# Row-picking prologue: one-hot work shared between VectorE and ScalarE, double-buffered broadcast ids, pad zeroing moved to ScalarE, picked features reversed

A Trainium2 kernel in raw Bass, reviewed for correctness before it was run.

## The reference

~~~python
import numpy as np
import jax
import jax.numpy as jnp
def _softmax(x, axis=-1):
    return jax.nn.softmax(x, axis=axis)
def _gelu(x):
    return jax.nn.gelu(x, approximate=True)
def _silu(x):
    return jax.nn.silu(x)
def _sigmoid(x):
    return jax.nn.sigmoid(x)
def _layernorm(x, axis=-1, eps=1e-05):
    m = jnp.mean(x, axis=axis, keepdims=True)
    v = jnp.var(x, axis=axis, keepdims=True)
    return (x - m) / jnp.sqrt(v + eps)
def _scatter_add(tgt, idx, src, axis=0):
    return tgt.at[idx].add(src)
def _segment_sum(src, seg, n):
    return jax.ops.segment_sum(src, seg, n)
kernel_name = 'mk_dlrm_tower_d1_rec_r8_4334e6'
def setup_inputs(seed: int=0):
    np.random.seed(seed)
    _w = jnp.asarray
    def _rec_inputs():
        import jax
        import jax.numpy as jnp
        _tk = jax.random.key(seed)
        dense_ctx = jax.random.normal(jax.random.fold_in(_tk, 190), (512, 16), jnp.float32)
        ids = jnp.stack([jax.random.randint(jax.random.fold_in(_tk, 200 + f), (512,), 0, v, jnp.int32) for f, v in enumerate([125000, 12500, 12500, 1250, 12500, 1000, 12500, 1250, 1250, 12500, 1000, 12500, 1000, 1250, 12500, 1250, 1250, 1250, 1250, 12500, 1250, 1250, 1250, 1000, 1000, 1000, 1250])], axis=1)
        tbl_0 = 0.05 * jax.random.normal(jax.random.fold_in(_tk, 500 + 0), (125000, 128), jnp.float32)
        tbl_1 = 0.05 * jax.random.normal(jax.random.fold_in(_tk, 500 + 1), (12500, 128), jnp.float32)
        tbl_2 = 0.05 * jax.random.normal(jax.random.fold_in(_tk, 500 + 2), (12500, 128), jnp.float32)
        tbl_3 = 0.05 * jax.random.normal(jax.random.fold_in(_tk, 500 + 3), (1250, 128), jnp.float32)
        tbl_4 = 0.05 * jax.random.normal(jax.random.fold_in(_tk, 500 + 4), (12500, 128), jnp.float32)
        tbl_5 = 0.05 * jax.random.normal(jax.random.fold_in(_tk, 500 + 5), (1000, 128), jnp.float32)
        tbl_6 = 0.05 * jax.random.normal(jax.random.fold_in(_tk, 500 + 6), (12500, 128), jnp.float32)
        tbl_7 = 0.05 * jax.random.normal(jax.random.fold_in(_tk, 500 + 7), (1250, 128), jnp.float32)
        tbl_8 = 0.05 * jax.random.normal(jax.random.fold_in(_tk, 500 + 8), (1250, 128), jnp.float32)
        tbl_9 = 0.05 * jax.random.normal(jax.random.fold_in(_tk, 500 + 9), (12500, 128), jnp.float32)
        tbl_10 = 0.05 * jax.random.normal(jax.random.fold_in(_tk, 500 + 10), (1000, 128), jnp.float32)
        tbl_11 = 0.05 * jax.random.normal(jax.random.fold_in(_tk, 500 + 11), (12500, 128), jnp.float32)
        tbl_12 = 0.05 * jax.random.normal(jax.random.fold_in(_tk, 500 + 12), (1000, 128), jnp.float32)
        tbl_13 = 0.05 * jax.random.normal(jax.random.fold_in(_tk, 500 + 13), (1250, 128), jnp.float32)
        tbl_14 = 0.05 * jax.random.normal(jax.random.fold_in(_tk, 500 + 14), (12500, 128), jnp.float32)
        tbl_15 = 0.05 * jax.random.normal(jax.random.fold_in(_tk, 500 + 15), (1250, 128), jnp.float32)
        tbl_16 = 0.05 * jax.random.normal(jax.random.fold_in(_tk, 500 + 16), (1250, 128), jnp.float32)
        tbl_17 = 0.05 * jax.random.normal(jax.random.fold_in(_tk, 500 + 17), (1250, 128), jnp.float32)
        tbl_18 = 0.05 * jax.random.normal(jax.random.fold_in(_tk, 500 + 18), (1250, 128), jnp.float32)
        tbl_19 = 0.05 * jax.random.normal(jax.random.fold_in(_tk, 500 + 19), (12500, 128), jnp.float32)
        tbl_20 = 0.05 * jax.random.normal(jax.random.fold_in(_tk, 500 + 20), (1250, 128), jnp.float32)
        tbl_21 = 0.05 * jax.random.normal(jax.random.fold_in(_tk, 500 + 21), (1250, 128), jnp.float32)
        tbl_22 = 0.05 * jax.random.normal(jax.random.fold_in(_tk, 500 + 22), (1250, 128), jnp.float32)
        tbl_23 = 0.05 * jax.random.normal(jax.random.fold_in(_tk, 500 + 23), (1000, 128), jnp.float32)
        tbl_24 = 0.05 * jax.random.normal(jax.random.fold_in(_tk, 500 + 24), (1000, 128), jnp.float32)
        tbl_25 = 0.05 * jax.random.normal(jax.random.fold_in(_tk, 500 + 25), (1000, 128), jnp.float32)
        tbl_26 = 0.05 * jax.random.normal(jax.random.fold_in(_tk, 500 + 26), (1250, 128), jnp.float32)
        _rk = jax.random.fold_in(_tk, 7)
        W_top1 = 0.0521996 * jax.random.normal(jax.random.fold_in(_tk, 801), (367, 512), jnp.float32)
        W_top2 = 0.0441942 * jax.random.normal(jax.random.fold_in(_tk, 802), (512, 256), jnp.float32)
        W_top3 = 0.0625 * jax.random.normal(jax.random.fold_in(_tk, 803), (256, 1), jnp.float32)
        b_top1 = jnp.zeros((512,), jnp.float32)
        b_top2 = jnp.zeros((256,), jnp.float32)
        return (dense_ctx, ids, tbl_0, tbl_1, tbl_2, tbl_3, tbl_4, tbl_5, tbl_6, tbl_7, tbl_8, tbl_9, tbl_10, tbl_11, tbl_12, tbl_13, tbl_14, tbl_15, tbl_16, tbl_17, tbl_18, tbl_19, tbl_20, tbl_21, tbl_22, tbl_23, tbl_24, tbl_25, tbl_26, W_top1, b_top1, W_top2, b_top2, W_top3)
    dense_ctx, ids, tbl_0, tbl_1, tbl_2, tbl_3, tbl_4, tbl_5, tbl_6, tbl_7, tbl_8, tbl_9, tbl_10, tbl_11, tbl_12, tbl_13, tbl_14, tbl_15, tbl_16, tbl_17, tbl_18, tbl_19, tbl_20, tbl_21, tbl_22, tbl_23, tbl_24, tbl_25, tbl_26, W_top1, b_top1, W_top2, b_top2, W_top3 = _rec_inputs()
    def _L0_rec_setup():
        import jax, jax.numpy as jnp
        import numpy as np
        NUM_FEATURES = 27
        EMBED_DIM = 128
        BATCH = 4096
        key = jax.random.key(seed)
        inputs = jax.random.normal(key, (BATCH, NUM_FEATURES, EMBED_DIM), dtype=jnp.float32)
        return {'inputs': inputs}
    _L0_rec_all = _L0_rec_setup()
    _L0_rec_in = {k: v for k, v in _L0_rec_all.items() if k in ()}
    del _L0_rec_all
    return {'dense_ctx': dense_ctx, 'ids': ids, 'tbl_0': tbl_0, 'tbl_1': tbl_1, 'tbl_2': tbl_2, 'tbl_3': tbl_3, 'tbl_4': tbl_4, 'tbl_5': tbl_5, 'tbl_6': tbl_6, 'tbl_7': tbl_7, 'tbl_8': tbl_8, 'tbl_9': tbl_9, 'tbl_10': tbl_10, 'tbl_11': tbl_11, 'tbl_12': tbl_12, 'tbl_13': tbl_13, 'tbl_14': tbl_14, 'tbl_15': tbl_15, 'tbl_16': tbl_16, 'tbl_17': tbl_17, 'tbl_18': tbl_18, 'tbl_19': tbl_19, 'tbl_20': tbl_20, 'tbl_21': tbl_21, 'tbl_22': tbl_22, 'tbl_23': tbl_23, 'tbl_24': tbl_24, 'tbl_25': tbl_25, 'tbl_26': tbl_26, 'W_top1': W_top1, 'b_top1': b_top1, 'W_top2': W_top2, 'b_top2': b_top2, 'W_top3': W_top3}
def reference(dense_ctx, ids, tbl_0, tbl_1, tbl_2, tbl_3, tbl_4, tbl_5, tbl_6, tbl_7, tbl_8, tbl_9, tbl_10, tbl_11, tbl_12, tbl_13, tbl_14, tbl_15, tbl_16, tbl_17, tbl_18, tbl_19, tbl_20, tbl_21, tbl_22, tbl_23, tbl_24, tbl_25, tbl_26, W_top1, b_top1, W_top2, b_top2, W_top3):
    import jax
    import jax.numpy as jnp
    def _L0_rec_ref(inputs):
        import jax, jax.numpy as jnp
        import numpy as np
        NUM_FEATURES = 27
        EMBED_DIM = 128
        BATCH = 4096
        interactions = jnp.einsum('bnd,bmd->bnm', inputs, inputs)
        n = inputs.shape[1]
        i, j = jnp.triu_indices(n, k=1)
        return interactions[:, i, j]
    e = jnp.stack([tbl_0[ids[:, 0]], tbl_1[ids[:, 1]], tbl_2[ids[:, 2]], tbl_3[ids[:, 3]], tbl_4[ids[:, 4]], tbl_5[ids[:, 5]], tbl_6[ids[:, 6]], tbl_7[ids[:, 7]], tbl_8[ids[:, 8]], tbl_9[ids[:, 9]], tbl_10[ids[:, 10]], tbl_11[ids[:, 11]], tbl_12[ids[:, 12]], tbl_13[ids[:, 13]], tbl_14[ids[:, 14]], tbl_15[ids[:, 15]], tbl_16[ids[:, 16]], tbl_17[ids[:, 17]], tbl_18[ids[:, 18]], tbl_19[ids[:, 19]], tbl_20[ids[:, 20]], tbl_21[ids[:, 21]], tbl_22[ids[:, 22]], tbl_23[ids[:, 23]], tbl_24[ids[:, 24]], tbl_25[ids[:, 25]], tbl_26[ids[:, 26]]], axis=1)
    z = _L0_rec_ref(e)
    z = z.reshape(z.shape[0], -1)
    h = jnp.concatenate([z, dense_ctx], axis=1)
    h = jnp.maximum(h @ W_top1 + b_top1, 0.0)
    h = jnp.maximum(h @ W_top2 + b_top2, 0.0)
    y = h @ W_top3
    return y
_drawn_inputs = setup_inputs
def setup_inputs(seed=0):
    import zlib
    import numpy as np
    out = dict(_drawn_inputs(seed))
    spreads = {'b_top1': (0.0, 0.1), 'b_top2': (0.0, 0.1)}
    factors = {}
    for name, (base, spread) in spreads.items():
        noise = np.random.default_rng([zlib.crc32(name.encode()), seed]).standard_normal(out[name].shape)
        drawn = base * np.exp(spread * noise) if base else spread * noise
        out[name] = jnp.asarray(drawn.astype(out[name].dtype))
    for name, factor in factors.items():
        out[name] = (out[name] * factor).astype(out[name].dtype)
    return out
~~~

## The kernel before

This version passed the check below.

~~~python
import concourse.bass as bass
from concourse import mybir
from contextlib import ExitStack
def dlrm_tower(nc, dense_rows, ids, picked_ids, gathered_tables, picked_tables,
               w1_chunks, b1_cols, w2, b2_cols, w3_cols, out):
    fp32 = mybir.dt.float32
    bf16 = mybir.dt.bfloat16
    fp16 = mybir.dt.float16
    i32 = mybir.dt.int32
    ALU = mybir.AluOpType
    ACT = mybir.ActivationFunctionType
    P = 128
    B, FG = ids.shape
    FP = picked_ids.shape[0]
    F = FG + FP
    D = gathered_tables[0].shape[1]
    T = B // P
    S = 4
    G = P // S
    Q = 32
    QUADS = [list(range(f, min(f + 4, FG))) for f in range(0, FG, 4)]
    NQ = len(QUADS)
    GB = 4
    GU = 2 * GB
    U = G // GU
    J = F - 1
    W = (J - TAIL) // 2
    DN = dense_rows.shape[0]
    BLOCK_ROWS = [W * W, W * W, W * W, J * TAIL]
    ROWS = BLOCK_ROWS[:3] + [BLOCK_ROWS[3] + DN]
    NC = len(ROWS)
    N1 = w2.shape[0] // P
    N2 = w2.shape[1] // P
    ORDER = [0, 2, 1, 3]
    V = 125
    CH = [t.shape[0] // V for t in picked_tables]
    CM = max(CH)
    BUFS = 2
    ctx = ExitStack()
    with ctx:
        def sb(name, shape, dt=fp32):
            return ctx.enter_context(nc.sbuf_tensor(name, shape, dt))
        def pb(name, shape, dt=fp32):
            return ctx.enter_context(nc.psum_tensor(name, shape, dt))
        def sem(name):
            return ctx.enter_context(nc.semaphore(name))
        ids_sb = sb("ids_sb", [P, T, FG], i32)
        pick_ids = sb("pick_ids", [V, FP, B], i32)
        pick_half = sb("pick_half", [V, 2, B], fp16)
        row_int = sb("row_int", [V, 2, CM], i32)
        row_no = sb("row_no", [V, 2, CM])
        table = sb("table", [V, 2, CM, D])
        parts = sb("parts", [V, BUFS, 2, CM, D], mybir.dt.float32r)
        hot = sb("hot", [V, BUFS, CM, B], mybir.dt.float32r)
        ident = sb("ident", [P, P])
        rows = sb("rows", [P, 2, FG, D])
        ET = sb("ET", [P, T, G, S, Q])
        gram = sb("gram", [P, 2, J, G])
        zT = sb("zT", [P, T, NC, P])
        w1_sb = sb("w1_sb", [P, NC, N1 * P])
        w2_sb = sb("w2_sb", [P, N1, N2 * P])
        w3_sb = sb("w3_sb", [P, N2])
        b1_sb = sb("b1_sb", [P, N1])
        b2_sb = sb("b2_sb", [P, N2])
        h1 = sb("h1", [P, N1, P])
        h2 = sb("h2", [P, N2, P])
        y_sb = sb("y_sb", [1, B])
        psT = pb("psT", [P, 2, 4, P])
        psG = pb("psG", [P, 2, 2, 512])
        psH = pb("psH", [P, 2, 4, P])
        psY = psH[0:1, 0, 3, :]
        def h1_psum(t, n):
            return psG[:, n // 2, n % 2, 0:P] if t == T - 1 else psH[:, n // 2, n % 2, :]
        psP = psG[:, :, 0, :]
        blocks = nc.dram_tensor("pair_blocks", (T, 2, P, W * G), fp32, kind="Internal").ap()
        tail = nc.dram_tensor("pair_tail", (T, P, TAIL * G), fp32, kind="Internal").ap()
        ids_in = sem("ids_in")
        ident_zero = sem("ident_zero")
        ident_ready = sem("ident_ready")
        pad_zero = sem("pad_zero")
        gram_zero = sem("gram_zero")
        w1_in = sem("w1_in")
        w2_in = sem("w2_in")
        small_in = sem("small_in")
        dense_in = sem("dense_in")
        gathered = [[sem(f"gathered_{t}_{q}") for q in range(NQ)] for t in range(T)]
        pick_ids_in = [sem(f"pick_ids_in_{k}") for k in range(FP)]
        row_int_ready = sem("row_int_ready")
        row_no_ready = sem("row_no_ready")
        table_in = [sem(f"table_in_{k}") for k in range(FP)]
        half_ready = sem("half_ready")
        hot_ready = sem("hot_ready")
        high_ready = sem("high_ready")
        rest_ready = sem("rest_ready")
        middle_ready = sem("middle_ready")
        low_ready = sem("low_ready")
        filled = sem("filled")
        picked = sem("picked")
        picked_out = sem("picked_out")
        et_dve = sem("et_dve")
        et_act = sem("et_act")
        multiplied = sem("multiplied")
        gram_dve = sem("gram_dve")
        gram_act = sem("gram_act")
        blocks_out = [sem(f"blocks_out_{t}") for t in range(T)]
        tail_out = [sem(f"tail_out_{t}") for t in range(T)]
        chunk_in = [[sem(f"chunk_in_{t}_{c}") for c in range(NC)] for t in range(T)]
        l1_done = sem("l1_done")
        l2_done = sem("l2_done")
        l3_done = sem("l3_done")
        h1_dve = sem("h1_dve")
        h1_act = sem("h1_act")
        h2_dve = sem("h2_dve")
        h2_act = sem("h2_act")
        y_ready = sem("y_ready")
        out_done = sem("out_done")
        BY_DVE = [n >= NQ and n % 2 == 0 for n in range(T * NQ)]
        def wait_copied(eng, n):
            if sum(BY_DVE[:n]):
                eng.wait_ge(et_dve, sum(BY_DVE[:n]))
            if n - sum(BY_DVE[:n]):
                eng.wait_ge(et_act, n - sum(BY_DVE[:n]))
        def quad_views(n):
            fs = QUADS[n % NQ]
            return (ET[:, n // NQ, :, :, fs[0]:fs[-1] + 1],
                    psT[:, n % 2, 0:len(fs), :].rearrange("d f (s g) -> d g s f", s=S))
        def unit_views(m, s):
            t, u = divmod(m, U)
            src = psG[Q * s:Q * s + J, m % 2, :, 0:GB * S * J].rearrange(
                "i b (g c) -> i b g c", c=S * J)[:, :, :, J * s:J * (s + 1)]
            dst = gram[Q * s:Q * s + J, t % 2, :, GU * u:GU * (u + 1)].rearrange("i j (b g) -> i b g j", g=GB)
            return dst, src
        steps = []
        for t in range(T):
            for u in range(U):
                steps.append(("unit", U * t + u))
                if t < T - 1 and u >= 1:
                    steps.append(("quad", NQ * (t + 1) + u - 1))
            if t < T - 1:
                rest = [("quad", NQ * (t + 1) + q) for q in range(U - 1, NQ)]
                layers = [("layer1", t - 1), ("layer2", t - 1), ("layer3", t - 1)] if t >= 1 else []
                for x in range(max(len(rest), len(layers))):
                    steps += layers[x:x + 1] + rest[x:x + 1]
        steps += [("layer1", T - 2), ("layer2", T - 2), ("chunk", 0), ("chunk", 1), ("layer3", T - 2),
                  ("chunk", 2), ("chunk", 3), ("relu1", T - 1), ("layer2", T - 1), ("layer3", T - 1)]
        block = ctx.enter_context(nc.Block())
        @block.sync
        def _(sp):
            sp.dma_start(ids_sb[:, :, :], ids.rearrange("(t p) f -> p t f", p=P)).then_inc(ids_in, 16)
            for k in range(FP):
                if k >= 1:
                    sp.dma_start(pick_ids[:, k, :], picked_ids[k].partition_broadcast(V)).then_inc(pick_ids_in[k], 16)
                if k >= 2:
                    sp.wait_ge(low_ready, k - 1)
                sp.dma_start(table[:, k % 2, 0:CH[k], :],
                             picked_tables[k].rearrange("(p c) d -> p c d", c=CH[k])).then_inc(table_in[k], 16)
            sp.dma_start(w1_sb[:, :, :], w1_chunks).then_inc(w1_in, 16)
            sp.dma_start(zT[BLOCK_ROWS[3]:ROWS[3], :, 3, :],
                         dense_rows.rearrange("k (t p) -> k t p", p=P)).then_inc(dense_in, 16)
            sp.dma_start(w2_sb[:, :, :], w2.rearrange("(k p) n -> p k n", p=P)).then_inc(w2_in, 16)
            sp.dma_start(b1_sb[:, :], b1_cols).then_inc(small_in, 16)
            sp.dma_start(b2_sb[:, :], b2_cols).then_inc(small_in, 16)
            sp.dma_start(w3_sb[:, :], w3_cols).then_inc(small_in, 16)
            def read_rows(t, c, block, i0, ni, w):
                src = block.rearrange("(s i) (j g) -> s i j g", s=S, g=G)[:, i0:i0 + ni, :, :].rearrange(
                    "s i j g -> (i j) s g")
                sp.dma_start(zT[0:ni * w, t, c, :].rearrange("r (s g) -> r s g", s=S), src
                             ).then_inc(chunk_in[t][c], 16)
            for t in range(T):
                sp.wait_ge(gram_dve, U * (t + 1))
                sp.wait_ge(gram_act, U * (t + 1))
                sp.dma_start(blocks[t].rearrange("b p c -> p b c"),
                             gram[:, t % 2, 0:2 * W, :].rearrange("p (b j) g -> p b (j g)", b=2)
                             ).then_inc(blocks_out[t], 16)
                sp.dma_start(tail[t], gram[:, t % 2, 2 * W:J, :].rearrange("p j g -> p (j g)")
                             ).then_inc(tail_out[t], 16)
                sp.wait_ge(blocks_out[t], 16)
                read_rows(t, 0, blocks[t, 0], 0, W, W)
                read_rows(t, 1, blocks[t, 1], 0, W, W)
                read_rows(t, 2, blocks[t, 1], W, W, W)
                sp.wait_ge(tail_out[t], 16)
                read_rows(t, 3, tail[t], 0, J, TAIL)
            sp.wait_ge(y_ready, T)
            sp.dma_start(out.rearrange("b o -> o b"), y_sb[:, :]).then_inc(out_done, 16)
            sp.wait_ge(out_done, 16)
        @block.gpsimd
        def _(pool):
            pool.memset(ident[:, :], 0.0).then_inc(ident_zero, 1)
            pool.wait_ge(ident_zero, 1)
            pool.affine_select(out=ident[:, :], in_=ident[:, :], compare_op=ALU.not_equal, fill=1.0, base=0,
                               pattern=[[-1, P]], channel_multiplier=1).then_inc(ident_ready, 1)
            pool.iota(row_int[:, 0, :], pattern=[[1, CM]], base=0, channel_multiplier=min(CH)).then_inc(row_int_ready, 1)
            pool.iota(row_int[:, 1, :], pattern=[[1, CM]], base=0, channel_multiplier=max(CH)).then_inc(row_int_ready, 1)
            pool.wait_ge(ids_in, 16)
            for t in range(T):
                if t >= 2:
                    pool.wait_ge(filled, NQ * (t - 1))
                for q in range(NQ):
                    for f in QUADS[q]:
                        pool.indirect_dma_start(
                            out=rows[:, t % 2, f, :], out_offset=None, in_=gathered_tables[f],
                            in_offset=bass.IndirectOffsetOnAxis(ap=ids_sb[:, t, f:f + 1], axis=0),
                        ).then_inc(gathered[t][q], 16)
        @block.tensor
        def _(pe):
            def transposes(n):
                t, q = divmod(n, NQ)
                pe.wait_ge(gathered[t][q], 16 * len(QUADS[q]))
                if n >= 2:
                    wait_copied(pe, n - 1)
                for x, f in enumerate(QUADS[q]):
                    last = pe.transpose(psT[:, n % 2, x, :], rows[:, t % 2, f, :], ident[:, :])
                last.then_inc(filled, 1)
            def pick(k):
                if k >= 2:
                    pe.wait_ge(picked_out, k - 1)
                for x, ready in enumerate((high_ready, low_ready)):
                    pe.wait_ge(ready, k + 1)
                    for c in range(CH[k]):
                        if x == 0:
                            pe.wait_ge(hot_ready, sum(CH[:k]) + c + 1)
                        last = pe.matmul(psP[:, k % 2, :], parts[:, k % BUFS, x, c, :], hot[:, k % BUFS, c, :],
                                         start=x == 0 and c == 0, stop=x == 1 and c == CH[k] - 1)
                last.then_inc(picked, 1)
            def product_unit(m):
                t, u = divmod(m, U)
                if u == 0:
                    wait_copied(pe, NQ * (t + 1))
                if m == 0:
                    pe.wait_ge(picked_out, FP)
                if m >= 2:
                    pe.wait_ge(gram_dve, m - 1)
                    pe.wait_ge(gram_act, m - 1)
                for x in range(GU):
                    group = ET[:, t, GU * u + x, :, :]
                    stationary = group.rearrange("d s f -> d (s f)")[:, 0:Q * (S - 1) + J]
                    o = psG[0:Q * (S - 1) + J, m % 2, x // GB, S * J * (x % GB):S * J * (x % GB + 1)]
                    last = pe.matmul(o, stationary, group[:, :, 1:F], start=True, stop=True)
                last.then_inc(multiplied, 1)
            def layer1(t):
                for c in range(NC):
                    pe.wait_ge(chunk_in[t][c], 16)
                if t == 0:
                    pe.wait_ge(w1_in, 16)
                    pe.wait_ge(dense_in, 16)
                else:
                    pe.wait_ge(y_ready, t)
                    pe.wait_ge(h2_act, t)
                for n in range(N1):
                    for c in range(NC):
                        last = pe.matmul(psH[:, n // 2, n % 2, :], w1_sb[0:ROWS[c], c, P * n:P * (n + 1)],
                                         zT[0:ROWS[c], t, c, :], start=c == 0, stop=c == NC - 1)
                    if n % 2 == 1:
                        last.then_inc(l1_done, 1)
            def last_layer1(c):
                if c == 0:
                    pe.wait_ge(gram_dve, U * T)
                    pe.wait_ge(gram_act, U * T)
                pe.wait_ge(chunk_in[T - 1][c], 16)
                for n in ORDER:
                    last = pe.matmul(psG[:, n // 2, n % 2, 0:P], w1_sb[0:ROWS[c], c, P * n:P * (n + 1)],
                                     zT[0:ROWS[c], T - 1, c, :], start=c == 0, stop=c == NC - 1)
                    if c == NC - 1:
                        last.then_inc(l1_done, 1)
            def layer2(t):
                if t == 0:
                    pe.wait_ge(w2_in, 16)
                if t < T - 1:
                    pe.wait_ge(h1_dve, 2 * (t + 1))
                    pe.wait_ge(h1_act, 2 * (t + 1))
                for k in ORDER:
                    pe.wait_ge(h1_dve if k < 2 else h1_act, 2 * t + 1 + k % 2)
                    for n in range(N2):
                        last = pe.matmul(psH[:, n, 2, :], w2_sb[:, k, P * n:P * (n + 1)], h1[:, k, :],
                                         start=k == ORDER[0], stop=k == ORDER[-1])
                        if k == ORDER[-1]:
                            last.then_inc(l2_done, 1)
            def layer3(t):
                if t == 0:
                    pe.wait_ge(small_in, 48)
                pe.wait_ge(h2_dve, t + 1)
                pe.wait_ge(h2_act, t + 1)
                for k in range(N2):
                    last = pe.matmul(psY, w3_sb[:, k:k + 1], h2[:, k, :], start=k == 0, stop=k == N2 - 1)
                last.then_inc(l3_done, 1)
            pe.wait_ge(ident_ready, 1)
            for x in range(max(FP, NQ)):
                if x < FP:
                    pick(x)
                if x < NQ:
                    transposes(x)
            pe.wait_ge(pad_zero, T)
            for step, x in steps:
                if step == "unit":
                    product_unit(x)
                elif step == "quad":
                    transposes(x)
                elif step == "layer1":
                    layer1(x)
                elif step == "layer2":
                    layer2(x)
                elif step == "layer3":
                    layer3(x)
                elif step == "chunk":
                    last_layer1(x)
        @block.vector
        def _(dve):
            def quad_copy(n):
                if BY_DVE[n]:
                    dve.wait_ge(filled, n + 1)
                    dve.tensor_copy(*quad_views(n)).then_inc(et_dve, 1)
            def halve(k):
                dve.wait_ge(pick_ids_in[k], 16)
                dve.tensor_copy(pick_half[:, k % 2, :], pick_ids[:, k, :]).then_inc(half_ready, 1)
                dve.wait_ge(half_ready, k + 1)
            def make_hot(k, chunks):
                for c in chunks:
                    no = row_no[:, int(CH[k] != min(CH)), c:c + 1]
                    dve.tensor_scalar(hot[:, k % BUFS, c, :], pick_ids[:, k, :], no, None, ALU.is_equal
                                      ).then_inc(hot_ready, 1)
            def split_rest(k):
                pass
            def split_low(k):
                dve.wait_ge(high_ready, k + 1)
                dve.tensor_tensor(parts[:, k % BUFS, 1, 0:CH[k], :], table[:, k % 2, 0:CH[k], :],
                                  parts[:, k % BUFS, 0, 0:CH[k], :], ALU.subtract).then_inc(low_ready, 1)
            def unit_copies(m):
                if m // U >= 2:
                    dve.wait_ge(blocks_out[m // U - 2], 16)
                    dve.wait_ge(tail_out[m // U - 2], 16)
                dve.wait_ge(multiplied, m + 1)
                dve.tensor_copy(*unit_views(m, 0))
                dve.tensor_copy(*unit_views(m, 1)).then_inc(gram_dve, 1)
            def relu1(t):
                for n in range(2):
                    dve.wait_ge(l1_done, 2 * t + 1 + (2 * n if t == T - 1 else 0))
                    dve.tensor_scalar(h1[:, n, :], h1_psum(t, n), b1_sb[:, n:n + 1], 0.0, ALU.add, ALU.max
                                      ).then_inc(h1_dve, 1)
            def relu2(t):
                dve.wait_ge(l2_done, N2 * t + 1)
                dve.tensor_scalar(h2[:, 0, :], psH[:, 0, 2, :], b2_sb[:, 0:1], 0.0, ALU.add, ALU.max
                                  ).then_inc(h2_dve, 1)
            def take_y(t):
                dve.wait_ge(l3_done, t + 1)
                dve.tensor_copy(y_sb[:, P * t:P * (t + 1)], psY).then_inc(y_ready, 1)
            dve.memset(gram[:, :, :, :].rearrange("p b j g -> p (b j g)"), 0.0).then_inc(gram_zero, 1)
            dve.wait_ge(gram_zero, 1)
            dve.wait_ge(row_int_ready, 2)
            dve.tensor_copy(row_no[:, :, :], row_int[:, :, :]).then_inc(row_no_ready, 1)
            dve.wait_ge(row_no_ready, 1)
            for k in range(FP):
                halve(k)
                if k >= BUFS:
                    dve.wait_ge(picked, k - BUFS + 1)
                make_hot(k, range(CH[k] // 2))
                split_rest(k)
                make_hot(k, range(CH[k] // 2, CH[k]))
                split_low(k)
                if 1 <= k <= T:
                    dve.memset(ET[:, k - 1, :, :, F:Q].rearrange("d g s f -> d (g s) f"), 0.0).then_inc(pad_zero, 1)
            dve.wait_ge(small_in, 48)
            for step, x in steps:
                if step == "unit":
                    unit_copies(x)
                elif step == "quad":
                    quad_copy(x)
                elif step in ("layer1", "relu1"):
                    relu1(x)
                elif step == "layer2":
                    relu2(x)
                elif step == "layer3":
                    take_y(x)
        @block.scalar
        def _(act):
            def quad_copy(n):
                if not BY_DVE[n]:
                    act.wait_ge(filled, n + 1)
                    act.copy(*quad_views(n)).then_inc(et_act, 1)
            def pick_copy(k):
                act.wait_ge(picked, k + 1)
                act.copy(ET[:, :, :, :, FG + k], psP[:, k % 2, :].rearrange("d (t s g) -> d t g s", t=T, s=S)
                         ).then_inc(picked_out, 1)
            def split(k):
                whole = table[:, k % 2, 0:CH[k], :]
                act.wait_ge(table_in[k], 16)
                if k >= BUFS:
                    act.wait_ge(picked, k - BUFS + 1)
                act.copy(parts[:, k % BUFS, 0, 0:CH[k], :], whole).then_inc(high_ready, 1)
            def unit_copies(m):
                if m // U >= 2:
                    act.wait_ge(blocks_out[m // U - 2], 16)
                    act.wait_ge(tail_out[m // U - 2], 16)
                act.wait_ge(multiplied, m + 1)
                act.copy(*unit_views(m, 2))
                act.copy(*unit_views(m, 3)).then_inc(gram_act, 1)
            def relu1(t):
                for n in range(2, 4):
                    act.wait_ge(l1_done, 2 * t + 2 + (2 * (n - 2) if t == T - 1 else 0))
                    act.activation(h1[:, n, :], h1_psum(t, n), ACT.Relu, bias=b1_sb[:, n:n + 1]).then_inc(h1_act, 1)
            def relu2(t):
                act.wait_ge(l2_done, N2 * (t + 1))
                act.activation(h2[:, 1, :], psH[:, 1, 2, :], ACT.Relu, bias=b2_sb[:, 1:2]).then_inc(h2_act, 1)
            act.dma_start(pick_ids[:, 0, :], picked_ids[0].partition_broadcast(V)).then_inc(pick_ids_in[0], 16)
            split(0)
            for x in range(max(FP, NQ)):
                if x + 1 < FP:
                    split(x + 1)
                if x < FP:
                    pick_copy(x)
                if x < NQ:
                    quad_copy(x)
            act.wait_ge(small_in, 48)
            act.wait_ge(gram_zero, 1)
            for step, x in steps:
                if step == "unit":
                    unit_copies(x)
                elif step == "quad":
                    quad_copy(x)
                elif step in ("layer1", "relu1"):
                    relu1(x)
                elif step == "layer2":
                    relu2(x)
def feature_order(sizes, picked):
    by_size = sorted(range(len(sizes)), key=lambda f: (-sizes[f], f))
    gather, pick = by_size[:-picked], by_size[-picked:]
    return gather, pick
def chunk_rows(features, n_dense):
    n = len(features)
    w = (n - 1 - TAIL) // 2
    def pair(i, j):
        a, b = sorted((features[i], features[j]))
        return a * n - a * (a + 1) // 2 + b - a - 1 if i < j else -1
    chunks = [[pair(i, j) for i in range(w) for j in range(1, w + 1)],
              [pair(i, j) for i in range(w) for j in range(w + 1, 2 * w + 1)],
              [pair(i, j) for i in range(w, 2 * w) for j in range(w + 1, 2 * w + 1)],
              [pair(i, j) for i in range(n - 1) for j in range(n - TAIL, n)]]
    chunks[3] += [n * (n - 1) // 2 + x for x in range(n_dense)]
    return [c + [-1] * (128 - len(c)) for c in chunks]
PICKED = 7
TAIL = 4
def kernel(**inputs):
    import numpy as np
    import concourse.bacc as bacc
    from concourse.bass_utils import run_bass_kernel_spmd
    def columns(v):
        return np.ascontiguousarray(np.asarray(v).reshape(-1, 128).T)
    ids = np.asarray(inputs["ids"])
    n_dense = inputs["dense_ctx"].shape[1]
    gather, pick = feature_order([inputs[f"tbl_{f}"].shape[0] for f in range(ids.shape[1])], PICKED)
    w1 = np.asarray(inputs["W_top1"])
    w1_chunks = np.zeros((128, 4, w1.shape[1]), w1.dtype)
    for c, chunk in enumerate(chunk_rows(gather + pick, n_dense)):
        for p, row in enumerate(chunk):
            if row >= 0:
                w1_chunks[p, c] = w1[row]
    arrays = {
        "in_dense": np.ascontiguousarray(np.asarray(inputs["dense_ctx"]).T),
        "in_ids": np.ascontiguousarray(ids[:, gather]),
        "in_picked_ids": np.ascontiguousarray(ids[:, pick].T),
        "in_w1": w1_chunks,
        "in_b1": columns(inputs["b_top1"]),
        "in_w2": np.ascontiguousarray(inputs["W_top2"]),
        "in_b2": columns(inputs["b_top2"]),
        "in_w3": columns(inputs["W_top3"]),
    }
    for f in gather + pick:
        arrays[f"in_tbl_{f}"] = np.ascontiguousarray(inputs[f"tbl_{f}"])
    nc = bacc.Bacc("TRN2", target_bir_lowering=False, num_devices=1)
    aps = {name: nc.dram_tensor(name, a.shape, mybir.dt.from_np(a.dtype), kind="ExternalInput").ap()
           for name, a in arrays.items()}
    out = nc.dram_tensor("out_y", (ids.shape[0], 1), mybir.dt.float32, kind="ExternalOutput").ap()
    dlrm_tower(nc, aps["in_dense"], aps["in_ids"], aps["in_picked_ids"],
               [aps[f"in_tbl_{f}"] for f in gather], [aps[f"in_tbl_{f}"] for f in pick],
               aps["in_w1"], aps["in_b1"], aps["in_w2"], aps["in_b2"], aps["in_w3"], out)
    r = run_bass_kernel_spmd(nc, [arrays], core_ids=[0])
    return r.results[0]["out_y"]
~~~

## The change

The prologue selects rows of the seven small tables by matmul with one-hot matrices, and VectorE carries most of that load. The change gives ScalarE the last one-hot chunk of each feature, computed as Relu(1 - |row - id|), and the zeroing of the `ET` pad columns, which it copies from the still-zero `gram`. The broadcast ids shrink to a two-slot buffer, the unused fp16 copy of the ids goes away, and the picked features are reversed so that the larger table comes last.

~~~diff
--- before.py
+++ after.py
@@ -3,10 +3,9 @@
 from contextlib import ExitStack
 def dlrm_tower(nc, dense_rows, ids, picked_ids, gathered_tables, picked_tables,
                w1_chunks, b1_cols, w2, b2_cols, w3_cols, out):
     fp32 = mybir.dt.float32
-    bf16 = mybir.dt.bfloat16
-    fp16 = mybir.dt.float16
+    fp32r = mybir.dt.float32r
     i32 = mybir.dt.int32
     ALU = mybir.AluOpType
     ACT = mybir.ActivationFunctionType
     P = 128
@@ -34,9 +33,8 @@
     ORDER = [0, 2, 1, 3]
     V = 125
     CH = [t.shape[0] // V for t in picked_tables]
     CM = max(CH)
-    BUFS = 2
     ctx = ExitStack()
     with ctx:
         def sb(name, shape, dt=fp32):
             return ctx.enter_context(nc.sbuf_tensor(name, shape, dt))
@@ -44,15 +42,15 @@
             return ctx.enter_context(nc.psum_tensor(name, shape, dt))
         def sem(name):
             return ctx.enter_context(nc.semaphore(name))
         ids_sb = sb("ids_sb", [P, T, FG], i32)
-        pick_ids = sb("pick_ids", [V, FP, B], i32)
-        pick_half = sb("pick_half", [V, 2, B], fp16)
+        pick_ids = sb("pick_ids", [V, 2, B], i32)
         row_int = sb("row_int", [V, 2, CM], i32)
         row_no = sb("row_no", [V, 2, CM])
         table = sb("table", [V, 2, CM, D])
-        parts = sb("parts", [V, BUFS, 2, CM, D], mybir.dt.float32r)
-        hot = sb("hot", [V, BUFS, CM, B], mybir.dt.float32r)
+        parts = sb("parts", [V, 2, 2, CM, D], fp32r)
+        distance = sb("distance", [V, B])
+        hot = sb("hot", [V, 2, CM, B], fp32r)
         ident = sb("ident", [P, P])
         rows = sb("rows", [P, 2, FG, D])
         ET = sb("ET", [P, T, G, S, Q])
         gram = sb("gram", [P, 2, J, G])
@@ -87,13 +85,12 @@
         pick_ids_in = [sem(f"pick_ids_in_{k}") for k in range(FP)]
         row_int_ready = sem("row_int_ready")
         row_no_ready = sem("row_no_ready")
         table_in = [sem(f"table_in_{k}") for k in range(FP)]
-        half_ready = sem("half_ready")
+        distance_ready = sem("distance_ready")
+        last_hot_ready = sem("last_hot_ready")
         hot_ready = sem("hot_ready")
         high_ready = sem("high_ready")
-        rest_ready = sem("rest_ready")
-        middle_ready = sem("middle_ready")
         low_ready = sem("low_ready")
         filled = sem("filled")
         picked = sem("picked")
         picked_out = sem("picked_out")
@@ -113,8 +110,10 @@
         h2_dve = sem("h2_dve")
         h2_act = sem("h2_act")
         y_ready = sem("y_ready")
         out_done = sem("out_done")
+        def row_number(k, c):
+            return row_no[:, int(CH[k] != min(CH)), c:c + 1]
         BY_DVE = [n >= NQ and n % 2 == 0 for n in range(T * NQ)]
         def wait_copied(eng, n):
             if sum(BY_DVE[:n]):
                 eng.wait_ge(et_dve, sum(BY_DVE[:n]))
@@ -147,10 +146,13 @@
         @block.sync
         def _(sp):
             sp.dma_start(ids_sb[:, :, :], ids.rearrange("(t p) f -> p t f", p=P)).then_inc(ids_in, 16)
             for k in range(FP):
+                if k >= 2:
+                    sp.wait_ge(hot_ready, sum(CH[:k - 1]) - (k - 1))
+                    sp.wait_ge(last_hot_ready, k - 1)
                 if k >= 1:
-                    sp.dma_start(pick_ids[:, k, :], picked_ids[k].partition_broadcast(V)).then_inc(pick_ids_in[k], 16)
+                    sp.dma_start(pick_ids[:, k % 2, :], picked_ids[k].partition_broadcast(V)).then_inc(pick_ids_in[k], 16)
                 if k >= 2:
                     sp.wait_ge(low_ready, k - 1)
                 sp.dma_start(table[:, k % 2, 0:CH[k], :],
                              picked_tables[k].rearrange("(p c) d -> p c d", c=CH[k])).then_inc(table_in[k], 16)
@@ -217,10 +219,13 @@
                 for x, ready in enumerate((high_ready, low_ready)):
                     pe.wait_ge(ready, k + 1)
                     for c in range(CH[k]):
                         if x == 0:
-                            pe.wait_ge(hot_ready, sum(CH[:k]) + c + 1)
-                        last = pe.matmul(psP[:, k % 2, :], parts[:, k % BUFS, x, c, :], hot[:, k % BUFS, c, :],
+                            if c < CH[k] - 1:
+                                pe.wait_ge(hot_ready, sum(CH[:k]) - k + c + 1)
+                            else:
+                                pe.wait_ge(last_hot_ready, k + 1)
+                        last = pe.matmul(psP[:, k % 2, :], parts[:, k % 2, x, c, :], hot[:, k % 2, c, :],
                                          start=x == 0 and c == 0, stop=x == 1 and c == CH[k] - 1)
                 last.then_inc(picked, 1)
             def product_unit(m):
                 t, u = divmod(m, U)
@@ -308,23 +313,19 @@
             def quad_copy(n):
                 if BY_DVE[n]:
                     dve.wait_ge(filled, n + 1)
                     dve.tensor_copy(*quad_views(n)).then_inc(et_dve, 1)
-            def halve(k):
+            def make_hot(k):
                 dve.wait_ge(pick_ids_in[k], 16)
-                dve.tensor_copy(pick_half[:, k % 2, :], pick_ids[:, k, :]).then_inc(half_ready, 1)
-                dve.wait_ge(half_ready, k + 1)
-            def make_hot(k, chunks):
-                for c in chunks:
-                    no = row_no[:, int(CH[k] != min(CH)), c:c + 1]
-                    dve.tensor_scalar(hot[:, k % BUFS, c, :], pick_ids[:, k, :], no, None, ALU.is_equal
+                if k >= 2:
+                    dve.wait_ge(picked, k - 1)
+                for c in range(CH[k] - 1):
+                    dve.tensor_scalar(hot[:, k % 2, c, :], pick_ids[:, k % 2, :], row_number(k, c), None, ALU.is_equal
                                       ).then_inc(hot_ready, 1)
-            def split_rest(k):
-                pass
             def split_low(k):
                 dve.wait_ge(high_ready, k + 1)
-                dve.tensor_tensor(parts[:, k % BUFS, 1, 0:CH[k], :], table[:, k % 2, 0:CH[k], :],
-                                  parts[:, k % BUFS, 0, 0:CH[k], :], ALU.subtract).then_inc(low_ready, 1)
+                dve.tensor_tensor(parts[:, k % 2, 1, 0:CH[k], :], table[:, k % 2, 0:CH[k], :],
+                                  parts[:, k % 2, 0, 0:CH[k], :], ALU.subtract).then_inc(low_ready, 1)
             def unit_copies(m):
                 if m // U >= 2:
                     dve.wait_ge(blocks_out[m // U - 2], 16)
                     dve.wait_ge(tail_out[m // U - 2], 16)
@@ -343,22 +344,14 @@
             def take_y(t):
                 dve.wait_ge(l3_done, t + 1)
                 dve.tensor_copy(y_sb[:, P * t:P * (t + 1)], psY).then_inc(y_ready, 1)
             dve.memset(gram[:, :, :, :].rearrange("p b j g -> p (b j g)"), 0.0).then_inc(gram_zero, 1)
-            dve.wait_ge(gram_zero, 1)
             dve.wait_ge(row_int_ready, 2)
             dve.tensor_copy(row_no[:, :, :], row_int[:, :, :]).then_inc(row_no_ready, 1)
             dve.wait_ge(row_no_ready, 1)
             for k in range(FP):
-                halve(k)
-                if k >= BUFS:
-                    dve.wait_ge(picked, k - BUFS + 1)
-                make_hot(k, range(CH[k] // 2))
-                split_rest(k)
-                make_hot(k, range(CH[k] // 2, CH[k]))
+                make_hot(k)
                 split_low(k)
-                if 1 <= k <= T:
-                    dve.memset(ET[:, k - 1, :, :, F:Q].rearrange("d g s f -> d (g s) f"), 0.0).then_inc(pad_zero, 1)
             dve.wait_ge(small_in, 48)
             for step, x in steps:
                 if step == "unit":
                     unit_copies(x)
@@ -379,14 +372,25 @@
             def pick_copy(k):
                 act.wait_ge(picked, k + 1)
                 act.copy(ET[:, :, :, :, FG + k], psP[:, k % 2, :].rearrange("d (t s g) -> d t g s", t=T, s=S)
                          ).then_inc(picked_out, 1)
-            def split(k):
-                whole = table[:, k % 2, 0:CH[k], :]
+            def split_high(k):
                 act.wait_ge(table_in[k], 16)
-                if k >= BUFS:
-                    act.wait_ge(picked, k - BUFS + 1)
-                act.copy(parts[:, k % BUFS, 0, 0:CH[k], :], whole).then_inc(high_ready, 1)
+                if k >= 2:
+                    act.wait_ge(picked, k - 1)
+                act.copy(parts[:, k % 2, 0, 0:CH[k], :], table[:, k % 2, 0:CH[k], :]).then_inc(high_ready, 1)
+            def make_last_hot(k):
+                act.wait_ge(pick_ids_in[k], 16)
+                act.activation(distance[:, :], pick_ids[:, k % 2, :], ACT.Abs, bias=row_number(k, CH[k] - 1),
+                               scale=-1.0).then_inc(distance_ready, 1)
+                act.wait_ge(distance_ready, k + 1)
+                act.activation(hot[:, k % 2, CH[k] - 1, :], distance[:, :], ACT.Relu, bias=1.0, scale=-1.0
+                               ).then_inc(last_hot_ready, 1)
+            def zero_pads(t):
+                act.wait_ge(gram_zero, 1)
+                act.copy(ET[:, t, :, :, F:Q].rearrange("d g s f -> d (g s) f"),
+                         gram[:, 0, 0:S * (Q - F), :].rearrange("d f g -> d (f g)").rearrange(
+                             "d (x f) -> d x f", f=Q - F)).then_inc(pad_zero, 1)
             def unit_copies(m):
                 if m // U >= 2:
                     act.wait_ge(blocks_out[m // U - 2], 16)
                     act.wait_ge(tail_out[m // U - 2], 16)
@@ -400,16 +404,21 @@
             def relu2(t):
                 act.wait_ge(l2_done, N2 * (t + 1))
                 act.activation(h2[:, 1, :], psH[:, 1, 2, :], ACT.Relu, bias=b2_sb[:, 1:2]).then_inc(h2_act, 1)
             act.dma_start(pick_ids[:, 0, :], picked_ids[0].partition_broadcast(V)).then_inc(pick_ids_in[0], 16)
-            split(0)
+            act.wait_ge(row_no_ready, 1)
+            split_high(0)
+            make_last_hot(0)
             for x in range(max(FP, NQ)):
                 if x + 1 < FP:
-                    split(x + 1)
+                    split_high(x + 1)
+                    make_last_hot(x + 1)
                 if x < FP:
                     pick_copy(x)
                 if x < NQ:
                     quad_copy(x)
+                if x < T:
+                    zero_pads(x)
             act.wait_ge(small_in, 48)
             act.wait_ge(gram_zero, 1)
             for step, x in steps:
                 if step == "unit":
@@ -422,9 +431,9 @@
                     relu2(x)
 def feature_order(sizes, picked):
     by_size = sorted(range(len(sizes)), key=lambda f: (-sizes[f], f))
     gather, pick = by_size[:-picked], by_size[-picked:]
-    return gather, pick
+    return gather, pick[::-1]
 def chunk_rows(features, n_dense):
     n = len(features)
     w = (n - 1 - TAIL) // 2
     def pair(i, j):
~~~

## The check

The check is the build for the chip, then a run in the instruction-level simulator with its race detector on. The run must end, and the outputs must be finite and agree with the reference within bounds. The ways it can end:

A. it passes
B. a data race: two accesses to the same memory (SBUF, PSUM or DRAM) that nothing orders, a PSUM bank conflict among them
C. a semaphore race: a wait that different increments can meet, or an increment or clear that is not ordered with a wait and can change what the wait sees
D. deadlock or hang: instructions wait on each other for ever, whether the build finds the cycle, the simulator stops, or the run times out
E. NaN or inf turns up in an output or on the way
F. wrong values: finite, but they differ from the reference by more than the check allows
G. a read of memory that was never written or still holds another tile's data, or an access out of bounds
H. the build refuses the kernel: no space, an operand or instruction that the hardware rules do not allow, or a check of the builder such as low-precision accumulation
I. the chip stops the program with an error

## The review, before the run

The sizes are B=512, T=4, FG=20, FP=7, F=27 and Q=32. The picked tables are six of 1000 rows and one of 1250. After `pick[::-1]`, CH = [8,8,8,8,8,8,10].

**`distance` (least trusted).** One [V, B] buffer serves all features, and only ScalarE touches it.
- The read after write is covered by `act.wait_ge(distance_ready, k + 1)`.
- That same wait orders the Abs of feature k before the Abs of k+1.
- The Relu of k reads `distance` and the Abs of k+1 overwrites it. No semaphore orders this pair: ScalarE never waits on `last_hot_ready`, and `pick_ids_in[k+1]` is gated only through feature k-1.
- Order therefore rests on ScalarE's strict FIFO. The later instruction cannot write ahead of the earlier one's reads, and `split_high(k+1)` always stands between them. A detector that demanded a semaphore here would report a race.

**`pick_ids`, two slots.** The load of feature k overwrites k-2.
- SP waits for `hot_ready` >= `sum(CH[:k - 1]) - (k - 1)`. That is 7 at k=2 and 35 at k=6, exactly VectorE's CH-1 chunks of features 0..k-2.
- SP also waits for `last_hot_ready` >= k-1, which covers ScalarE's reads.

**`hot`.**
- VectorE writes chunks 0..CH-2 after `picked` >= k-1. ScalarE writes the last chunk after the same wait in `split_high`.
- PE waits `sum(CH[:k]) - k + c + 1` for VectorE's chunks. For k=6 that is 43 to 51, and 6*7+9 = 51 increments exist. The last chunk waits for `last_hot_ready` >= k+1.
- Chunk 7 of slot 0 changes writer from ScalarE (k=4) to VectorE (k=6). PE's pick of feature 4 stands between them, because VectorE waits for `picked` >= 5.

**`table` and `parts`.** The old `BUFS` was 2, so the literal 2s give the same slots and waits. No use of `BUFS`, `fp16`, `half_ready` or `pick_half` remains.

**`gram` and pads.** `dve.wait_ge(gram_zero, 1)` has gone from VectorE.
- Its first copy into `gram` waits on `multiplied`. PE increments that only after `pe.wait_ge(pad_zero, T)`, and ScalarE increments `pad_zero` only after `act.wait_ge(gram_zero, 1)`. The memset is therefore still ordered before the copy.
- The same chain orders ScalarE's pad reads of `gram` before either engine writes it.
- `zero_pads` runs for x=0..3, so `pad_zero` reaches 4.
- The source is 20*32 = 640 elements viewed as [128, 5]. The destination is 32*4 = 128 rows of Q-F = 5. The shapes agree and the source is initialised.

**Deadlock.**
- Before `pick_copy(x)`, ScalarE needs `table_in[x+1]`, `pick_ids_in[x+1]` and `picked` >= x.
- Those depend on hots and splits of features at most x-1, all issued earlier on ScalarE or independent of its blocked point.
- `row_no_ready` needs only GpSimd's iotas and VectorE.
- SP reaches the `small_in` loads without needing anything that waits for them.

**Numerics.**
- Rows and ids stay below 1250, so the distance is an exact integer in fp32. Relu(1-d) is exactly 1 at d=0 and 0 elsewhere, and float32r holds both.
- `row_number` picks the multiplier 10 row for the last feature and 8 otherwise.
- The reversal reaches tables, ids and `chunk_rows` through the same list, so the W1 permutation follows.

**Legality.**
- Abs reads int32 with a [125,1] fp32 bias pointer.
- Relu takes `bias=1.0` as a constant. This depends on the builder accepting that constant, which seems likely.
- The Trainium skill's page "ScalarE: Activation LUTs" says that abs, relu and copy appear in every table set, so no function is missing.
- SBUF use falls: `pick_ids` drops from 14336 to 4096 bytes per partition, and `distance` takes the 2048 that `pick_half` had.

**PSUM.** Banks and their readers are unchanged.

Chances: A 0.80, B 0.09, C 0.01, D 0.02, E 0.01, F 0.02, G 0.01, H 0.04, I 0.00.
Forecast: A.

## The result

The version failed with a data race.

~~~text
RaceCondition: Single-core race (core 0)
WRITE(distance) without proper synchronization with prior op READ(distance) which is Activation instruction #4, but this WRITE is only synchronized with Activation instructions through #3.
Prior Instruction I-1236 : ACT Activation wait:S[distance_ready]>=1 out=[dt.float32r@hot_set+3584:[[10240, 125], [1, 512]]] in=[dt.float32@distance_set:[[512, 125], [1, 512]], 1, -1, 0] func=ActivationFunctionType.Relu  update:S[last_hot_ready]++1
Current Instruction I-1240 : ACT Activation wait:S[pick_ids_in_1]>=16 out=[dt.float32@distance_set:[[512, 125], [1, 512]]] in=[dt.int32@pick_ids_set+512:[[1024, 125], [1, 512]], dt.float32@row_no_set+7:[[20, 125], [1, 1]], -1, 0] func=ActivationFunctionType.Abs  update:S[distance_ready]++1
~~~

## The repair

A later version passed the same check. Against the failing version:

~~~diff
--- before.py
+++ after.py
@@ -48,7 +48,6 @@
         row_no = sb("row_no", [V, 2, CM])
         table = sb("table", [V, 2, CM, D])
         parts = sb("parts", [V, 2, 2, CM, D], fp32r)
-        distance = sb("distance", [V, B])
         hot = sb("hot", [V, 2, CM, B], fp32r)
         ident = sb("ident", [P, P])
         rows = sb("rows", [P, 2, FG, D])
@@ -379,11 +378,12 @@
                     act.wait_ge(picked, k - 1)
                 act.copy(parts[:, k % 2, 0, 0:CH[k], :], table[:, k % 2, 0:CH[k], :]).then_inc(high_ready, 1)
             def make_last_hot(k):
+                columns = hot[:, k % 2, CH[k] - 1, :]
                 act.wait_ge(pick_ids_in[k], 16)
-                act.activation(distance[:, :], pick_ids[:, k % 2, :], ACT.Abs, bias=row_number(k, CH[k] - 1),
+                act.activation(columns, pick_ids[:, k % 2, :], ACT.Abs, bias=row_number(k, CH[k] - 1),
                                scale=-1.0).then_inc(distance_ready, 1)
                 act.wait_ge(distance_ready, k + 1)
-                act.activation(hot[:, k % 2, CH[k] - 1, :], distance[:, :], ACT.Relu, bias=1.0, scale=-1.0
+                act.activation(columns, columns, ACT.Relu, bias=1.0, scale=-1.0
                                ).then_inc(last_hot_ready, 1)
             def zero_pads(t):
                 act.wait_ge(gram_zero, 1)
~~~

## Which parts matter

Each of these was run through the same check:

- only the part of the repair at lines 382 to 386 (from `act.wait_ge(pick_ids_in[k], 16)`) of the failing version: passed the check

## Why

**The fault.** `distance = sb("distance", [V, B])` is a single buffer that ScalarE writes and reads again for every picked feature. `make_last_hot(k)` writes it with the Abs activation, waits with `act.wait_ge(distance_ready, k + 1)`, and reads it with the Relu. That wait orders the Relu of feature k after its own Abs. No wait orders the Abs of feature k+1, which overwrites the buffer, after the Relu of feature k, which reads it.

**The order of events.**
- ScalarE issues its DMA, then `split_high(0)`, then the Abs and the Relu of feature 0. Waits aside, these are its first four instructions in the code, which fits the tool's #3 for the Abs and #4 for the Relu.
- The loop's first trip issues `split_high(1)` and then the Abs of feature 1.
- The tool's two instructions are that Relu and that Abs. The prior one waits `S[distance_ready]>=1` and writes `hot_set+3584`, which is 7*512, the last chunk of slot 0. The current one waits `S[pick_ids_in_1]>=16` and reads `pick_ids_set+512`, which is slot 1.
- The wait on `distance_ready` proves that the Abs of feature 0 is complete. Completion of the Relu shows in `last_hot_ready`, and nothing before the second Abs waits for that or for another consequence of it. Hence "only synchronized with Activation instructions through #3".

**It is not confined to the first pair.** For later features the indirect waits are one short every time.
- Before the Abs of k+1, `split_high(k+1)` waits for `picked` >= k. That covers PE's use of features 0..k-1, and so their Relus.
- The load behind `pick_ids_in[k+1]` waits for `last_hot_ready` >= k, which again covers 0..k-1.
- The Relu of feature k is left out, so the gap exists for all six successive pairs of the seven features.

**What the repair does.** `columns = hot[:, k % 2, CH[k] - 1, :]` becomes the destination of the Abs and both input and output of the Relu.
- The Abs of feature 1 now writes slot 1, while the Relu of feature 0 works in slot 0.
- A slot is next touched by feature k+2. By then `split_high(k+2)` has waited for `picked` >= k+1. PE gives that increment only after `pe.wait_ge(last_hot_ready, k + 1)`, so the Relu of feature k is provably complete.
- Within a feature, the wait on `distance_ready` orders the in-place Relu after the Abs.

This removes the unordered overwrite rather than hiding it. It uses double buffering and waits that `hot` already had.

**Which lines count.** The part at lines 382 to 386 passed by itself, so the redirected activations are sufficient. Deleting the `distance` allocation only removes a buffer that no longer has a user.

Another repair would keep the buffer and put `act.wait_ge(last_hot_ready, k)` before the Abs for k >= 1. This is not run.

The passing partial run leaves the rest of the change intact, including the moved pad zeroing, the two-slot ids and the reversed feature order. None of these caused the failure.

## On a chip

Probably only the checker objects, but nothing shown settles it. The Trainium skill's "PSUM — Partial Sum Buffer" says ScalarE's queue is strict FIFO, and in the code a whole `split_high` copy stands between the Relu and the next Abs. "VectorE: DVE Perf Modes" measures stale same-engine reads after a write without a semaphore; the opposite case here, a write after a read, is not measured in it.

## The review in hindsight

The review found the exact pair and then gave it the wrong letter. It wrote "No semaphore orders this pair", and even "A detector that demanded a semaphore here would report a race", yet put 0.80 on A and 0.09 on B.

The step that went wrong is "Order therefore rests on ScalarE's strict FIFO". That argues about what the engine would do, while the check asks whether a wait proves the earlier instruction complete. The review assumed, without support, that the detector accepts program order on one engine for a write after a read.

The code gave a hint against it, though only for a read after a write. `act.wait_ge(distance_ready, k + 1)` is a ScalarE wait on ScalarE's own preceding instruction, needless if program order were enough there. The passing version had the same form in `dve.wait_ge(row_no_ready, 1)` and `pool.wait_ge(ident_zero, 1)`. Neither shows how the detector treats a write after a read. Elsewhere in its own trace the review closed the reuse of `pick_ids`, `hot` and `gram` with semaphore waits, and that of `table` and `parts` by their unchanged waits. `distance` was the one new buffer, and its reuse was closed by queue order alone.

The counts it gave for `hot_ready`, `last_hot_ready` and `pad_zero`, and its argument for `gram`, are consistent with the run of the partial repair.

## What to carry to other kernels

When a change adds a scratch buffer that one engine writes and reads in every trip, look for the wait that orders the next trip's write after this trip's read. The producer's semaphore orders the read after the write but not the next write after that read, and here the race detector did not take program order on ScalarE as a substitute. Check whether indirect waits reach the latest reader or stop one trip short, as `picked` and the load gate did here. Writing the intermediate into the already double-buffered destination can remove the hazard without a new semaphore; check then that the destination's readers wait for the final write and that its dtype holds the intermediate.
